# A change to a kernel

A Trainium2 kernel in Tile for eight cores. Each change is traced through the code before it is run; then its result is given, and at the end why.

## The reference

~~~python
import numpy as np
import jax
import jax.numpy as jnp
def _softmax(x, axis=-1):
    return jax.nn.softmax(x, axis=axis)
def _gelu(x):
    return jax.nn.gelu(x, approximate=True)
def _silu(x):
    return jax.nn.silu(x)
def _sigmoid(x):
    return jax.nn.sigmoid(x)
def _layernorm(x, axis=-1, eps=1e-5):
    m = jnp.mean(x, axis=axis, keepdims=True)
    v = jnp.var(x, axis=axis, keepdims=True)
    return (x - m) / jnp.sqrt(v + eps)
def _scatter_add(tgt, idx, src, axis=0):
    return tgt.at[idx].add(src)
def _segment_sum(src, seg, n):
    return jax.ops.segment_sum(src, seg, n)
kernel_name = 'mk_rec_standalone_d1_rec_40f637'
def setup_float32(seed: int = 0):
    np.random.seed(seed)
    _w = jnp.asarray
    def _rec_inputs():
        import jax
        import jax.numpy as jnp
        _rk = jax.random.key(0)
        r_x = 7.22013e-05 + 1.00017 * jax.random.normal(jax.random.fold_in(_rk, 1), (4096, 512), jnp.float32)
        return r_x
    r_x = _rec_inputs()
    def _L0_rec_setup():
        import jax, jax.numpy as jnp
        import numpy as np
        IN, H1, H2, H3, H4, OUT = (512, 2048, 2048, 1024, 512, 1)
        key = jax.random.key(0)
        ks = jax.random.split(key, 12)
        def lin(k, fan_in, fan_out):
            bound = 1.0 / np.sqrt(fan_in)
            k1, k2 = jax.random.split(k)
            W = jax.random.uniform(k1, (fan_out, fan_in), jnp.float32, -bound, bound)
            b = jax.random.uniform(k2, (fan_out,), jnp.float32, -bound, bound)
            return (W, b)
        x = jax.random.normal(ks[0], (16384, IN), jnp.float32)
        cross_w = jnp.ones((IN,), jnp.float32)
        cross_b = jnp.zeros((IN,), jnp.float32)
        W1, b1 = lin(ks[1], IN, H1)
        W2, b2 = lin(ks[2], H1, H2)
        W3, b3 = lin(ks[3], H2, H3)
        W4, b4 = lin(ks[4], H3, H4)
        Wo, bo = lin(ks[5], H4, OUT)
        return {'x': x, 'cross_w': cross_w, 'cross_b': cross_b, 'W1': W1, 'b1': b1, 'W2': W2, 'b2': b2, 'W3': W3, 'b3': b3, 'W4': W4, 'b4': b4, 'Wo': Wo, 'bo': bo}
    _L0_rec_all = _L0_rec_setup()
    _L0_rec_in = {k: v for k, v in _L0_rec_all.items() if k in ('cross_w', 'cross_b', 'W1', 'b1', 'W2', 'b2', 'W3', 'b3', 'W4', 'b4', 'Wo', 'bo', )}
    del _L0_rec_all
    return {
        "r_x": r_x,
        "L0_rec_cross_w": _L0_rec_in["cross_w"],
        "L0_rec_cross_b": _L0_rec_in["cross_b"],
        "L0_rec_W1": _L0_rec_in["W1"],
        "L0_rec_b1": _L0_rec_in["b1"],
        "L0_rec_W2": _L0_rec_in["W2"],
        "L0_rec_b2": _L0_rec_in["b2"],
        "L0_rec_W3": _L0_rec_in["W3"],
        "L0_rec_b3": _L0_rec_in["b3"],
        "L0_rec_W4": _L0_rec_in["W4"],
        "L0_rec_b4": _L0_rec_in["b4"],
        "L0_rec_Wo": _L0_rec_in["Wo"],
        "L0_rec_bo": _L0_rec_in["bo"],
    }
def reference_float32(r_x, L0_rec_cross_w, L0_rec_cross_b, L0_rec_W1, L0_rec_b1, L0_rec_W2, L0_rec_b2, L0_rec_W3, L0_rec_b3, L0_rec_W4, L0_rec_b4, L0_rec_Wo, L0_rec_bo):
    import jax
    import jax.numpy as jnp
    def _L0_rec_ref(x, cross_w, cross_b, W1, b1, W2, b2, W3, b3, W4, b4, Wo, bo):
        import jax, jax.numpy as jnp
        import numpy as np
        IN, H1, H2, H3, H4, OUT = (512, 2048, 2048, 1024, 512, 1)
        xw = x @ cross_w
        h = x * xw[:, None] + cross_b + x
        h = jax.nn.relu(h @ W1.T + b1)
        h = jax.nn.relu(h @ W2.T + b2)
        h = jax.nn.relu(h @ W3.T + b3)
        h = jax.nn.relu(h @ W4.T + b4)
        return h @ Wo.T + bo
    y = _L0_rec_ref(r_x, L0_rec_cross_w, L0_rec_cross_b, L0_rec_W1, L0_rec_b1, L0_rec_W2, L0_rec_b2, L0_rec_W3, L0_rec_b3, L0_rec_W4, L0_rec_b4, L0_rec_Wo, L0_rec_bo)
    return y
_drawn_inputs = setup_float32
def setup_float32(seed=0):
    import zlib
    import numpy as np
    out = dict(_drawn_inputs(seed))
    spreads = {'L0_rec_cross_w': (1.0, 0.2), 'L0_rec_cross_b': (0.0, 0.8)}
    factors = {'L0_rec_b1': 27.041, 'L0_rec_b2': 8.0, 'L0_rec_b3': 8.0, 'L0_rec_b4': 4.327}
    for name, (base, spread) in spreads.items():
        noise = np.random.default_rng([zlib.crc32(name.encode()), seed]).standard_normal(out[name].shape)
        drawn = base * np.exp(spread * noise) if base else spread * noise
        out[name] = jnp.asarray(drawn.astype(out[name].dtype))
    for name, factor in factors.items():
        out[name] = (out[name] * factor).astype(out[name].dtype)
    return out
def setup_inputs():
    return {k: jnp.asarray(v).astype(jnp.bfloat16) for k, v in setup_float32(0).items()}
def reference(**inputs):
    out = reference_float32(**{k: v.astype(jnp.float32) for k, v in inputs.items()})
    return jax.tree.map(lambda v: v.astype(jnp.bfloat16), out)
~~~

## The kernel

This version passes the check below. Lines that stand in the diff are not repeated here, as marked.

~~~python
from concourse import mybir
BF = mybir.dt.bfloat16
F32 = mybir.dt.float32
ACT = mybir.ActivationFunctionType
ALU = mybir.AluOpType
ET = mybir.EngineType
P = 128
T = 512
H = 256
def input_shard_spec():
    return {"r_x": (("core_a", "core_b", "hbm"), None)}
def kernel(tc, ins, outs):
    nc = tc.nc
    out = outs[0]
    x = ins["r_x"]
    W1, W2, W3, W4 = [ins["L0_rec_W%d" % i] for i in (1, 2, 3, 4)]
    with (
        tc.sbuf_pool(name="const", bufs=1) as cp,
# ... lines 19 to 25 stand in the diff
        tc.sbuf_pool(name="scl", bufs=4) as hp,
        tc.psum_pool(name="ps", bufs=8) as pp,
        tc.manual_schedule(),
    ):
        def bank(dtype=F32, n=T, p=P):
            return pp.tile([p, n], dtype, name="ps", tag="ps")
        def shared(tag):
            return (lp if tag == "left" else ip).tile([P, 5 * T], BF, name=tag, tag=tag)
        def four(t, o, n):
            return t[:, o : o + 4 * n].rearrange("p (k n) -> p k n", k=4)
        t = shared("right")
        xT = [four(t, s * 4 * H, H) for s in (0, 1)]
        w1 = []
        wlow = rp.tile([P, 8 * T], BF, name="wlow", tag="raw")
        def load_w1(r, n):
            t = four(shared("left"), 0, n) if n == T else four(wlow, 4 * r, n)
            nc.sync.dma_start_transpose(out=t, in_=W1[r : r + n, :])
            for m in range(n // P):
                w1.append(t[:, :, m * P : (m + 1) * P])
        nc.sync.dma_start_transpose(out=xT[0][:], in_=x[0:H, :])
        load_w1(0, 256)
        nc.sync.dma_start_transpose(out=xT[1][:], in_=x[H:T, :])
        load_w1(256, 256)
        load_w1(512, 256)
        load_w1(768, 256)
        load_w1(1024, 512)
        load_w1(1536, 512)
        raws = []
        for Wl, pairs in ((W2, 8), (W3, 4)):
            for i in range(pairs):
                t = rp.tile([P, 16, 2 * P], BF, name="raw", tag="raw")
                nc.sync.dma_start_transpose(out=t[:], in_=Wl[i * 256 : (i + 1) * 256, :])
                raws.append(t)
        w4 = rp.tile([P, 8, T], BF, name="w4", tag="raw")
        nc.sync.dma_start_transpose(out=w4[:], in_=W4[:, :])
        crow = cp.tile([8, P], BF, name="crow")
        nc.gpsimd.dma_start(out=crow[0:4, :], in_=ins["L0_rec_cross_w"][:].rearrange("(k p) -> k p", p=P))
        nc.gpsimd.dma_start(out=crow[4:8, :], in_=ins["L0_rec_cross_b"][:].rearrange("(k p) -> k p", p=P))
        ident = cp.tile([64, 64], BF, name="ident")
        nc.gpsimd.memset(ident[:], 1.0)
        nc.gpsimd.affine_select(
            out=ident[:], in_=ident[:], compare_op=ALU.is_equal, fill=0.0, base=0,
            pattern=[[-1, 64]], channel_multiplier=1,
        )
        prow = cp.tile([64, P], BF, name="prow")
        off = {}
        r = 0
        for n in ("b1", "b2", "b3", "b4", "Wo"):
            v = ins["L0_rec_" + n]
            src = v[:, :].flatten() if n == "Wo" else v[:]
            k = src.shape[0] // P
            nc.gpsimd.dma_start(out=prow[r : r + k, :], in_=src.rearrange("(k p) -> k p", p=P))
            off[n] = r
            r += k
        npar = r
        bo = cp.tile([1, 1], BF, name="bo")
        nc.gpsimd.dma_start(out=bo[:], in_=ins["L0_rec_bo"][:].unsqueeze(1))
        z = cp.tile([P, T], BF, name="z")
        nc.vector.memset(z[:], 0.0)
        warm = bank()
        for _ in range(6):
            nc.tensor.matmul(warm[:], lhsT=z[:, 0:P], rhs=z[:], start=True, stop=True)
        zf = cp.tile([P, 1], F32, name="zf")
        nc.scalar.activation(zf[:], z[:, 0:1], ACT.Relu)
        cps = bank(BF, 8)
        nc.tensor.transpose(cps[:], crow[:], ident[0:8, 0:8])
        cwb = cp.tile([P, 8], BF, name="cwb")
        nc.vector.tensor_copy(cwb[:], cps[:])
        cbb = cwb[:, 4:8]
        nc.tensor.matmul(warm[:, 0:H], lhsT=z[:, 0:P], rhs=z[:, 0:H], start=True, stop=True)
        cbf = cp.tile([P, 4], F32, name="cbf")
        nc.vector.tensor_copy(cbf[:], cps[:, 4:8])
        xw1 = ip.tile([P, 5 * T // 2], F32, name="right", tag="right")[:, 0:T].rearrange("p (s t) -> p s t", s=2)
        l1t = ip.tile([P, 5 * T // 2], F32, name="right", tag="right")
        h0t = shared("right")
        h0 = [four(h0t, s * 4 * H, H) for s in (0, 1)]
        def cross(s):
            xw = bank()
            for k in range(4):
                nc.tensor.matmul(xw[:, 0:H], lhsT=cwb[:, k : k + 1].to_broadcast([P, P]), rhs=xT[s][:, k, :], start=k == 0, stop=k == 3)
            return xw
        def widen(s, xw):
            nc.scalar.activation(xw1[:, s, :], xw[:, 0:H], ACT.Identity, bias=1.0)
        def scale(s, ks):
            for k in ks:
                t = hp.tile([P, H], F32, name="h0t", tag="h0t")
                nc.vector.tensor_tensor(out=t[:], in0=xw1[:, s, :], in1=xT[s][:, k, :], op=ALU.mult)
                if k:
                    nc.scalar.activation(h0[s][:, k, :], t[:], ACT.Identity, bias=cbf[:, k : k + 1])
                else:
                    nc.gpsimd.tensor_scalar(
                        out=h0[s][:, k, :], in0=t[:], scalar1=cbf[:, k : k + 1], scalar2=None, op0=ALU.add
                    )
        par = cp.tile([P, 64], F32, name="par")
        parb = cp.tile([P, 64], BF, name="parb")
        def params():
            pt = bank(BF, 64)
            nc.tensor.transpose(pt[:, :npar], prow[:npar, :], ident[:npar, :npar])
            nc.vector.tensor_copy(parb[:, :npar], pt[:, :npar])
            nc.vector.tensor_copy(par[:, :npar], pt[:, :npar])
        c1 = cp.tile([P, 2], F32, name="c1")
        def l1(j, s, rhs):
            ps = bank()
            for m in (0, 1):
                for k in range(4):
                    nc.tensor.matmul(
                        ps[:, m * H : (m + 1) * H], lhsT=w1[2 * j + m][:, k, :], rhs=rhs[s][:, k, :],
                        start=k == 0, stop=k == 3, skip_group_check=True,
                    )
            return ps
        def l1_bias():
            ps = bank(n=2)
            for m in (0, 1):
                for k in range(4):
                    nc.tensor.matmul(
                        ps[:, m : m + 1], lhsT=w1[m][:, k, :], rhs=cbb[:, k : k + 1], start=k == 0, stop=k == 3,
                        skip_group_check=True,
                    )
            return ps
        def l1_unscaled(ps, s):
            t = l1t[:, s * T : (s + 1) * T].rearrange("p (m t) -> p m t", m=2)
            nc.vector.tensor_tensor(
                out=t, in0=ps[:].rearrange("p (m t) -> p m t", m=2),
                in1=xw1[:, s : s + 1, :].to_broadcast([P, 2, H]), op=ALU.mult,
            )
            return t
        def l1_evac(src, j, s, bias):
            for m in (0, 1):
                nc.scalar.activation(
                    h1[:, 2 * j + m, s * H : (s + 1) * H], src[:, m * H : (m + 1) * H], ACT.Relu,
                    bias=bias[:, m : m + 1],
                )
        def l1_b(j):
            b = off["b1"] + 2 * j
            return par[:, b : b + 2]
        FORMS = (
            (0, 0, 1, 1, ALU.add), (1, 0, 0, 0, ALU.subtract), (0, 0, 0, 1, ALU.add), (1, 0, 1, 1, ALU.add),
# ... lines 163 to 174 stand in the diff
            def dsum_dd(self, j):
                b11, b21, b12, b22 = self.blocks(j)
                nc.vector.tensor_tensor(out=self.dd[:, j, :], in0=b11, in1=b22, op=ALU.add)
            def dsum_rest(self, j):
                b11, b21, b12, b22 = self.blocks(j)
                h, d, vec = self.h, self.d[j], nc.vector
                vec.tensor_tensor(out=d[:, 1, :], in0=b21, in1=b11, op=ALU.subtract)
                vec.tensor_tensor(out=d[:, 0, :], in0=b12, in1=b22, op=ALU.subtract)
                vec.tensor_tensor(
                    out=d[:, 2:4, :], in0=h[:, 2 * j : 2 * j + 2, 0:H], in1=h[:, 2 * j : 2 * j + 2, H:T], op=ALU.add
                )
            def dsum(self, j):
                self.dsum_dd(j)
                self.dsum_rest(j)
# ... lines 189 to 195 stand in the diff
                    (0, b[0][1], b[1][1], ALU.subtract),
                    (4, b[1][0], b[1][1], ALU.add),
# ... lines 198 to 204 stand in the diff
        dda = cp.tile([P, 8, H], BF, name="dda")
        ddb = cp.tile([P, 8, H], BF, name="ddb")
        R1.sums(da, dda)
# ... lines 208 to 240 stand in the diff
                    nc.tensor.matmul(
                        ps, lhsT=lhs[:, k, :], rhs=rhs(k), start=start and k == 0, stop=k == 3, skip_group_check=True
                    )
        def f32t(name, tag=None):
            return tp.tile([P, H], F32, name=name, tag=tag or name)
        def small(name):
            return qp.tile([P, P], F32, name=name, tag=name)
        class Pair:
            def __init__(self, ws, R, hn, i, b0):
                self.ws, self.R, self.hn = ws, R, hn
                self.lo, self.hi = 2 * i, 2 * i + 1
                self.bl, self.bh = [par[:, b0 + m : b0 + m + 1] for m in (self.lo, self.hi)]
            def mul(self, m, ps, start):
                ws, h, d, t = self.ws, self.R.h, self.R.d, self.ws.t
                lhs = {
                    1: lambda k: ws.get(0)[:, k, :], 2: lambda k: ws.get(3)[:, k, :], 3: lambda k: t[:, 2 * k, 0:P],
                    4: lambda k: t[:, 2 * k + 1, P : 2 * P], 5: lambda k: ws.get(2)[:, k, :],
                    6: lambda k: ws.get(1)[:, k, :], 7: lambda k: ws.get(4)[:, k, :],
                }[m]
                rhs = {
                    1: lambda k: self.R.dd[:, k, :], 2: lambda k: h[:, 2 * k, 0:H], 3: lambda k: d[k][:, 0, :],
                    4: lambda k: d[k][:, 1, :], 5: lambda k: h[:, 2 * k + 1, H:T], 6: lambda k: d[k][:, 2, :],
                    7: lambda k: d[k][:, 3, :],
                }[m]
                n = ws.n
                for k in range(n):
                    nc.tensor.matmul(
                        ps[:, 0:H], lhsT=lhs(k), rhs=rhs(k), start=start and k == 0, stop=k == n - 1,
                        skip_group_check=True,
                    )
            def out(self, r, c, src):
                nc.scalar.activation(
# ... lines 273 to 286 stand in the diff
                pa, pb, pc = bank(), bank(), bank()
# ... lines 288 to 294 stand in the diff
                self.out(1, 0, pb[:, 0:H])
                self.mul(3, pa, False)
                self.out(0, 1, pa[:, 0:H])
# ... lines 298 to 304 stand in the diff
                nc.scalar.copy(s2[:], pb[:, 0:H])
                work()
# ... lines 307 to 410 stand in the diff
        x1w = cross(1)
        p01 = l1(0, 1, xT)
        scale(0, (0, 1))
        widen(1, x1w)
        scale(0, (2, 3))
        scale(1, range(4))
        params()
        pb1 = l1_bias()
        b = off["b1"]
        nc.vector.tensor_tensor(out=c1[:], in0=pb1[:], in1=par[:, b : b + 2], op=ALU.add)
        r0 = l1_unscaled(p00, 0)
        l1_evac(r0.rearrange("p m t -> p (m t)"), 0, 0, c1)
        r1 = l1_unscaled(p01, 1)
        l1_evac(l1(1, 0, h0), 1, 0, l1_b(1))
        l1_evac(r1.rearrange("p m t -> p (m t)"), 0, 1, c1)
        l1_evac(l1(2, 0, h0), 2, 0, l1_b(2))
        R1.dsum(0)
        l1_evac(l1(1, 1, h0), 1, 1, l1_b(1))
        R1.dsum(1)
        l1_evac(l1(2, 1, h0), 2, 1, l1_b(2))
        R1.dsum(2)
# ... lines 432 to 505 stand in the diff
        def relu(o, i, m, eng):
            b = par[:, off["b4"] + m : off["b4"] + m + 1]
            if eng == 0:
                nc.scalar.activation(o, i, ACT.Relu, bias=b)
            else:
                nc.vector.tensor_scalar(out=o, in0=i, scalar1=b, scalar2=0.0, op0=ALU.add, op1=ALU.max)
        wo = off["Wo"]
        one = cp.tile([P, P], BF, name="one")
        nc.gpsimd.memset(one[:], 0.0)
        nc.gpsimd.memset(one[:, 0:1], 1.0)
        wo3 = cp.tile([P, P], BF, name="wo3")
        nc.gpsimd.memset(wo3[:], 0.0)
        nc.gpsimd.tensor_copy(wo3[:, 0:1], parb[:, wo + 3 : wo + 4])
        bof = cp.tile([1, 1], F32, name="bof")
        nc.gpsimd.tensor_copy(bof[:], bo[:])
        r4 = ip.tile([P, 5 * T // 2], F32, name="right", tag="right")[:, 0 : 2 * T].rearrange("p (m t) -> p m t", m=2)
        r42 = lp.tile([P, 5 * T // 2], F32, name="left", tag="left")
        zz = [[hp.tile([P, H], F32, name="zz%d%d" % (j, i), tag="h0t") for i in (0, 1)] for j in (0, 1)]
        z4 = cp.tile([P, T], BF, name="z4")
        l4 = bank()
        for k in (0, 1, 2, 3, 4, 5, 7, 6):
            nc.tensor.matmul(
                l4[:], lhsT=w4[:, k, 2 * P : 3 * P], rhs=h3[:, k, :], start=k == 0, stop=k == 6
            )
        def early():
            late()
            relu(r42[:, 0:T], l4[:], 2, 0)
            for half in (0, 1):
                nc.vector.tensor_scalar(
                    out=zz[0][half][:], in0=r42[:, half * H : (half + 1) * H], scalar1=par[:, wo + 2 : wo + 3],
                    scalar2=None, op0=ALU.mult,
                )
        seen = [0, 0]
        def weigh(m, half):
            sl = slice(half * H, (half + 1) * H)
            n = seen[half]
            seen[half] += 1
            nc.vector.scalar_tensor_tensor(
                out=z4[:, sl] if n else zz[1][half][:], in0=r4[:, m, sl], scalar=par[:, wo + m : wo + m + 1],
                in1=zz[n][half][:], op0=ALU.mult, op1=ALU.add,
            )
        Q = H // 2
        pieces = [slice(0, H), slice(H, H + Q), slice(H + Q, T)]
        h4 = [cp.tile([P, sl.stop - sl.start], BF, name="h4_%d" % i) for i, sl in enumerate(pieces)]
        def block3(i):
            sl = pieces[i]
            n = sl.stop - sl.start
            ps = bank()
            for k in range(8):
                nc.tensor.matmul(
                    ps[:, 0:n], lhsT=w4[:, k, 3 * P : 4 * P], rhs=h3[:, k, sl], start=k == 0, stop=k == 7
                )
            relu(h4[i][:], ps[:, 0:n], 3, i // 2)
        def mid():
# ... lines 560 to 566 stand in the diff
        block3(2)
        py = [bank() for _ in pieces]
        def out_z(i, first):
            sl = pieces[i]
            nc.tensor.matmul(
                py[i][:, 0 : sl.stop - sl.start], lhsT=one[:], rhs=z4[:, sl], start=first, stop=not first
            )
        def out_h(i, first):
            n = pieces[i].stop - pieces[i].start
            nc.tensor.matmul(py[i][:, 0:n], lhsT=wo3[:], rhs=h4[i][:], start=first, stop=not first)
        out_h(1, True)
        out_z(1, False)
        out_z(0, True)
        out_h(0, False)
        out_z(2, True)
        out_h(2, False)
        mine = cp.tile([1, T], BF, name="mine")
        for i in (1, 0, 2):
            sl = pieces[i]
            n = sl.stop - sl.start
            if i == 0:
                nc.scalar.activation(mine[:, sl], py[i][0:1, 0:n], ACT.Identity, bias=bof[:])
            else:
                nc.vector.tensor_scalar(out=mine[:, sl], in0=py[i][0:1, 0:n], scalar1=bof[:], scalar2=None, op0=ALU.add)
        every = cp.tile([1, 8, T], BF, name="every")
        with tc.collective(replica_groups=[list(range(8))], shared_outs=[every[:]], sems=1) as cc:
            (recv,) = cc.sems
            inc = cc.remote_dma_broadcast_einops(every[:], mine[:], remote_sem=recv, repeat="R p f -> S p R f")
            cc.wait_inc(recv, inc, acquire=[every[:]])
        nc.sync.dma_start(out=out[:, :].flatten().rearrange("(o t) -> o t", o=1), in_=every[:].rearrange("p r f -> p (r f)"))
~~~

## The check

Each version is built for the chip and then run in the instruction-level simulator with its race detector on. The run must end, and the outputs must be finite and agree with the reference within bounds. A version can fail by a data race, a semaphore race, a deadlock, NaN or inf, wrong values, a read of memory that it has not written, or a refusal by the build. The simulator fills memory that was never written with NaN and refuses most reads of bytes that still belong to an earlier tile. Tile gives a tile its slot at its first write; tiles of one tag take their slots in the order in which the code first writes them, while other ready work may be reordered; a deadlock over slots is found when the kernel is built. The race detector takes semaphore waits and drains, with what follows from them, as order. Queue order serves between TensorE's matmuls and transposes, except in the row-tile case below; on another engine it does not order a compute instruction's write after an earlier compute instruction's read, whatever the distance. It also counts as data races, when nothing orders them, two engines on one PSUM bank and 32-partition quadrant, reads included; two matmuls from different row tiles of one tiling mode into one bank and quadrant; and two Pool instructions in which different Q7 cores both read or both write the same 16 partitions, the cores being counted from each operand's start partition. A wait on an engine's compute instruction covers its earlier compute instructions. Most reads of SBUF or PSUM bytes last written under another tensor's name are refused, padding included.

## Change 1, to the kernel above

~~~diff
--- before.py
+++ after.py
@@ -19,7 +19,7 @@
         tc.sbuf_pool(name="raw", bufs=4) as rp,
         tc.sbuf_pool(name="sums", bufs=2) as sp,
         tc.sbuf_pool(name="diag", bufs=4) as gp,
-        tc.sbuf_pool(name="left", bufs=2) as lp,
+        tc.sbuf_pool(name="left", bufs=3) as lp,
         tc.sbuf_pool(name="right", bufs=4) as ip,
         tc.sbuf_pool(name="small", bufs=1) as qp,
         tc.sbuf_pool(name="tmp", bufs=2) as tp,
@@ -163,12 +163,13 @@
             (0, 1, 1, 1, ALU.subtract),
         )
         class Right:
-            def __init__(self, name, n):
-                self.h = cp.tile([P, 2 * n, T], BF, name=name)
+            def __init__(self, h):
+                self.h = h
                 self.inner = [None, None]
             def sums(self, d, dd):
                 self.d, self.dd = d, dd
-                self.src = [dd, self.h[:, ::2, 0:H]]
+            def src(self, i, k):
+                return self.d[k][:, 3, :] if i else self.dd[:, k, :]
             def blocks(self, j):
                 h = self.h
                 return h[:, 2 * j, 0:H], h[:, 2 * j + 1, 0:H], h[:, 2 * j, H:T], h[:, 2 * j + 1, H:T]
@@ -189,7 +190,7 @@
             def insum(self, i, kk, eng):
                 if not self.inner[i]:
                     self.inner[i] = shared("right")[:].rearrange("p (n k t) -> p n k t", n=5, k=4)
-                b = [[self.src[i][:, 2 * kk + r, c * P : (c + 1) * P] for c in (0, 1)] for r in (0, 1)]
+                b = [[self.src(i, 2 * kk + r)[:, c * P : (c + 1) * P] for c in (0, 1)] for r in (0, 1)]
                 for n, l, r, op in (
                     (2, b[0][0], b[1][1], ALU.add),
                     (1, b[1][0], b[0][0], ALU.subtract),
@@ -198,7 +199,7 @@
                     (3, b[0][0], b[0][1], ALU.add),
                 ):
                     eng.tensor_tensor(out=self.inner[i][:, n, kk, :], in0=l, in1=r, op=op)
-        R1 = Right("h1", 8)
+        R1 = Right(cp.tile([P, 16, T], BF, name="h1"))
         h1 = R1.h
         da = [cp.tile([P, 4, H], BF, name="da%d" % j) for j in range(8)]
         db = [cp.tile([P, 4, H], BF, name="db%d" % j) for j in range(8)]
@@ -208,33 +209,32 @@
         class WSums:
             def __init__(self, t):
                 self.t, self.n = t, t.shape[1] // 2
-                self.s, self.s03 = None, {}
+                self.s = {}
                 self.a = [[t[:, c::2, r * P : (r + 1) * P] for c in (0, 1)] for r in (0, 1)]
             def sum(self, n, eng):
-                if n in (0, 3):
-                    self.s03[n] = gp.tile([P, 8, P], BF, name="s%d" % n, tag="s%d" % n)
-                elif not self.s:
-                    self.s = sp.tile([P, 3, 8, P], BF, name="ws", tag="ws")
+                pool = gp if n in (0, 4) else sp
+                self.s[n] = pool.tile([P, 8, P], BF, name="s%d" % n, tag="s%d" % n)
                 f = FORMS[n]
                 eng.tensor_tensor(out=self.get(n), in0=self.a[f[0]][f[1]], in1=self.a[f[2]][f[3]], op=f[4])
             def get(self, n):
-                t = self.s03[n][:] if n in (0, 3) else self.s[:, {1: 0, 2: 1, 4: 2}[n]]
-                return t[:, : self.n, :]
+                return self.s[n][:, : self.n, :]
         class Inner:
             def __init__(self, i, wa, wb):
                 self.i = i
                 self.s = shared("left")[:].rearrange("p (n k m) -> p n k m", n=5, k=4)
-                self.a = [[w.s03[3 * i][:, c::2, :] for c in (0, 1)] for w in (wa, wb)]
+                self.w = wa, wb
+            @property
+            def a(self):
+                return [[w.s[4 * self.i][:, c::2, :] for c in (0, 1)] for w in self.w]
             def sum(self, n, eng):
                 f = FORMS[n]
                 eng.tensor_tensor(out=self.s[:, n], in0=self.a[f[0]][f[1]], in1=self.a[f[2]][f[3]], op=f[4])
             def mul(self, R, n, ps, start):
-                S, D, B = self.s, R.inner[self.i], R.src[self.i]
-                lhs = [S[:, 0], self.a[0][0], S[:, 2], S[:, 3], self.a[1][1], S[:, 1], S[:, 4]]
+                S, D = self.s, R.inner[self.i]
                 lhs = {1: S[:, 0], 2: S[:, 3], 3: self.a[0][0], 4: self.a[1][1], 5: S[:, 2], 6: S[:, 1], 7: S[:, 4]}[n]
                 rhs = {
-                    1: lambda k: D[:, 2, k, :], 2: lambda k: B[:, 2 * k, 0:P], 3: lambda k: D[:, 0, k, :],
-                    4: lambda k: D[:, 1, k, :], 5: lambda k: B[:, 2 * k + 1, P:H], 6: lambda k: D[:, 3, k, :],
+                    1: lambda k: D[:, 2, k, :], 2: lambda k: R.src(self.i, 2 * k)[:, 0:P], 3: lambda k: D[:, 0, k, :],
+                    4: lambda k: D[:, 1, k, :], 5: lambda k: R.src(self.i, 2 * k + 1)[:, P:H], 6: lambda k: D[:, 3, k, :],
                     7: lambda k: D[:, 4, k, :],
                 }[n]
                 for k in range(4):
@@ -273,14 +273,16 @@
                     self.hn[:, self.hi if r else self.lo, c * H : (c + 1) * H], src, ACT.Relu,
                     bias=self.bh if r else self.bl,
                 )
-            def last(self, pa, pb, vu, vy):
+            def last_u(self, pb, v, work):
                 self.mul(7, pb, False)
                 u = f32t("u", "uy")
-                nc.vector.tensor_tensor(out=u[:], in0=vu[:], in1=pb[:, 0:H], op=ALU.add)
+                nc.vector.tensor_tensor(out=u[:], in0=v[:], in1=pb[:, 0:H], op=ALU.add)
                 self.out(0, 0, u[:])
+                work()
+            def last_y(self, pa, v):
                 self.mul(6, pa, False)
                 y = f32t("y", "uy")
-                nc.vector.tensor_tensor(out=y[:], in0=vy[:], in1=pa[:, 0:H], op=ALU.add)
+                nc.vector.tensor_tensor(out=y[:], in0=v[:], in1=pa[:, 0:H], op=ALU.add)
                 self.out(1, 1, y[:])
             def plain(self, work, mid=None):
                 vec = nc.vector
@@ -288,7 +290,7 @@
                 q = self.start(pa, pb, work[0])
                 work[1]()
                 self.mul(1, pc, True)
-                v = f32t("v", "vy")
+                v = f32t("v")
                 vec.tensor_tensor(out=v[:], in0=pc[:, 0:H], in1=q[:], op=ALU.subtract)
                 work[2]()
                 self.mul(4, pb, False)
@@ -298,7 +300,8 @@
                 work[3]()
                 if mid:
                     mid()
-                self.last(pa, pb, v, v)
+                self.last_u(pb, v, work[4])
+                self.last_y(pa, v)
             def start(self, pa, pb, work):
                 self.mul(2, pb, True)
                 s2 = f32t("s2")
@@ -307,104 +310,106 @@
                 self.mul(5, pa, True)
                 s5 = f32t("s5")
                 nc.scalar.copy(s5[:], pa[:, 0:H])
-                q = f32t("q", "vu")
+                q = f32t("q")
                 nc.vector.tensor_tensor(out=q[:], in0=s2[:], in1=s5[:], op=ALU.add)
                 return q
-            def first(self, work, M, N):
-                vec, act, R = nc.vector, nc.scalar, self.R
+            def first(self, work, M, K):
+                act, R = nc.scalar, self.R
                 def add(o, a, b, op=ALU.add):
-                    vec.tensor_tensor(out=o, in0=a, in1=b, op=op)
+                    nc.vector.tensor_tensor(out=o, in0=a, in1=b, op=op)
                 pa, pb = bank(), bank()
-                ibm, iam, ic = [bank()[:, 0:H] for _ in range(3)]
-                ibm, iam, icn, icm = ibm[:, 0:P], iam[:, 0:P], ic[:, 0:P], ic[:, P:H]
-                m1n, vim = f32t("m1"), small("vim")
-                if N:
-                    ibn, ian = [bank()[:, 0:P] for _ in range(2)]
-                    s2, s2n, vin = f32t("s2"), f32t("s2"), small("vin")
-                    self.mul(5, pa, True)
-                    q = f32t("s5")
-                    act.copy(q[:], pa[:, 0:H])
-                    work[0]()
+                q = self.start(pa, pb, work[0])
+                ib, ia, ic = [bank()[:, 0:P] for _ in range(3)]
+                c2, c5, qi, vi, w = [small(n + "m") for n in ("c2", "c5", "qi", "vi", "w")]
+                v, m1, m7 = f32t("v"), f32t("m1"), None
+                M.mul(R, 2, ib, True)
+                act.copy(c2[:], ib)
+                M.mul(R, 5, ia, True)
+                act.copy(c5[:], ia)
+                add(qi[:], c2[:], c5[:])
+                M.mul(R, 1, ic, True)
+                add(vi[:], ic, qi[:], ALU.subtract)
+                M.mul(R, 4, ib, False)
+                act.copy(m1[:, 0:P], ib)
+                M.mul(R, 3, ia, False)
+                add(v[:, P:H], ia, q[:, P:H], ALU.subtract)
+                add(w[:], vi[:], q[:, 0:P], ALU.subtract)
+                work[1]()
+                self.mul(4, pb, False)
+                self.out(1, 0, pb[:, 0:H])
+                M.mul(R, 7, ib, False)
+                add(v[:, 0:P], w[:], ib)
+                if K:
+                    kb, ka, kc = ic, bank()[:, 0:P], pb[:, 0:P]
+                    c2, c5, qi, vk, w = [small(n + "k") for n in ("c2", "c5", "qi", "vi", "w")]
+                    m7, u = f32t("m7"), f32t("u", "uy")
+                    K.mul(R, 2, kb, True)
+                    act.copy(c2[:], kb)
+                    K.mul(R, 5, ka, True)
+                    act.copy(c5[:], ka)
+                    work[2]()
+                    add(qi[:], c2[:], c5[:])
+                    K.mul(R, 1, kc, True)
+                    add(vk[:], kc, qi[:], ALU.subtract)
+                    K.mul(R, 4, kb, False)
+                    act.copy(m7[:, 0:P], kb)
+                    K.mul(R, 3, ka, False)
+                    add(u[:, P:H], v[:, P:H], ka)
+                    add(w[:], v[:, 0:P], vk[:])
                 else:
-                    q = self.start(pa, pb, work[0])
-                vu = f32t("v", "vy") if not N else f32t("vu")
-                inn = ([(N, ibn, ian, icn, vin, "n")] if N else []) + [(M, ibm, iam, icm, vim, "m")]
-                tmp = []
-                for I, ib, ia, ic, vi, n in inn:
-                    c2, c5, qi = [small(x + n) for x in ("c2", "c5", "qi")]
-                    I.mul(R, 2, ib, True)
-                    act.copy(c2[:], ib)
-                    I.mul(R, 5, ia, True)
-                    act.copy(c5[:], ia)
-                    tmp.append((qi, c2, c5))
-                for qi, c2, c5 in tmp:
-                    add(qi[:], c2[:], c5[:])
-                for (I, ib, ia, ic, vi, n), t in zip(inn, tmp):
-                    I.mul(R, 1, ic, True)
-                    add(vi[:], ic, t[0][:], ALU.subtract)
-                if N:
-                    N.mul(R, 4, ibn, False)
-                    act.copy(s2n[:, 0:P], ibn)
-                    N.mul(R, 3, ian, False)
-                    act.copy(s2[:, P:H], ian)
-                M.mul(R, 4, ibm, False)
-                act.copy(m1n[:, 0:P], ibm)
-                M.mul(R, 3, iam, False)
-                add(vu[:, P:H], iam, q[:, P:H], ALU.subtract)
-                w = small("w")
-                add(w[:], vim[:], q[:, 0:P], ALU.subtract)
-                work[1]()
-                self.mul(4, pb, bool(N))
-                if N:
-                    N.mul(R, 7, ibn, False)
-                    add(s2[:, 0:P], vin[:], ibn)
-                    c21 = f32t("c21")
-                    add(c21[:], s2[:], pb[:, 0:H])
-                    self.out(1, 0, c21[:])
-                    N.mul(R, 6, ian, False)
-                    add(s2n[:, P:H], vin[:], ian)
-                else:
-                    self.out(1, 0, pb[:, 0:H])
-                M.mul(R, 7, ibm, False)
-                add(vu[:, 0:P], w[:], ibm)
-                M.mul(R, 6, iam, False)
-                add(m1n[:, P:H], vim[:], iam)
-                vy = vu
-                if N:
-                    vy = f32t("vy")
-                    add(vy[:], vu[:], s2[:], ALU.subtract)
-                work[2]()
+                    work[2]()
                 self.mul(3, pa, False)
                 self.out(0, 1, pa[:, 0:H])
-                work[3]()
-                self.last(pa, pb, vu, vy)
-                return m1n, s2n if N else None
-            def second(self, work, m1, s2):
-                vec, act = nc.vector, nc.scalar
+                M.mul(R, 6, ia, False)
+                if K:
+                    work[3]()
+                    add(m1[:, P:H], vi[:], ia)
+                    K.mul(R, 7, kb, False)
+                    add(u[:, 0:P], w[:], kb)
+                    self.out(0, 0, u[:])
+                    K.mul(R, 6, ka, False)
+                    add(m7[:, P:H], vk[:], ka)
+                    work[4]()
+                else:
+                    add(m1[:, P:H], vi[:], ia)
+                    work[3]()
+                    self.last_u(pb, v, work[4])
+                self.last_y(pa, v)
+                return m1, m7
+            def second(self, work, m1, m7):
+                vec = nc.vector
                 pa, pb = bank(), bank()
-                if s2:
-                    s5, vu, vy, c21 = f32t("s5"), f32t("vu"), f32t("vy"), f32t("c21")
+                v = f32t("v")
+                if m7:
+                    s2, s5, q, u = f32t("s2"), f32t("s5"), f32t("q"), f32t("u", "uy")
                     self.mul(5, pa, True)
-                    act.copy(s5[:], pa[:, 0:H])
+                    nc.scalar.copy(s5[:], pa[:, 0:H])
                     work[0]()
-                    vec.tensor_tensor(out=vu[:], in0=m1[:], in1=s5[:], op=ALU.subtract)
-                    vec.tensor_tensor(out=vy[:], in0=vu[:], in1=s2[:], op=ALU.subtract)
-                    work[1]()
-                    self.mul(4, pb, True)
-                    vec.tensor_tensor(out=c21[:], in0=s2[:], in1=pb[:, 0:H], op=ALU.add)
-                    self.out(1, 0, c21[:])
-                else:
-                    q = self.start(pa, pb, work[0])
-                    vu = vy = f32t("v", "vy")
-                    vec.tensor_tensor(out=vu[:], in0=m1[:], in1=q[:], op=ALU.subtract)
+                    self.mul(2, pb, True)
+                    nc.scalar.copy(s2[:], pb[:, 0:H])
+                    vec.tensor_tensor(out=q[:], in0=s2[:], in1=s5[:], op=ALU.add)
+                    vec.tensor_tensor(out=v[:], in0=m1[:], in1=q[:], op=ALU.subtract)
+                    vec.tensor_tensor(out=u[:], in0=v[:], in1=m7[:], op=ALU.add)
+                    self.mul(3, pa, False)
+                    self.out(0, 1, pa[:, 0:H])
+                    self.out(0, 0, u[:])
                     work[1]()
                     self.mul(4, pb, False)
                     self.out(1, 0, pb[:, 0:H])
-                work[2]()
-                self.mul(3, pa, False)
-                self.out(0, 1, pa[:, 0:H])
-                work[3]()
-                self.last(pa, pb, vu, vy)
+                    for g in (2, 3, 4):
+                        work[g]()
+                else:
+                    q = self.start(pa, pb, work[0])
+                    vec.tensor_tensor(out=v[:], in0=m1[:], in1=q[:], op=ALU.subtract)
+                    work[1]()
+                    self.mul(4, pb, False)
+                    self.out(1, 0, pb[:, 0:H])
+                    work[2]()
+                    self.mul(3, pa, False)
+                    self.out(0, 1, pa[:, 0:H])
+                    work[3]()
+                    self.last_u(pb, v, work[4])
+                self.last_y(pa, v)
         x0w = cross(0)
         widen(0, x0w)
         p00 = l1(0, 0, xT)
@@ -432,74 +437,78 @@
         W = [WSums(r) for r in raws] + [WSums(w4[:, :, 0 : 2 * P])]
         def sums(*ws):
             return lambda: [W[x].sum(n, nc.vector) for x, n in ws if x < 13]
+        R1.insum(0, 0, nc.gpsimd)
         W[0].sum(4, nc.gpsimd)
         for j in range(3, 8):
             for half in (0, 1):
                 l1_evac(l1(j, half, h0), j, half, l1_b(j))
             if j < 7:
                 R1.dsum(j)
+            if j in (3, 5):
+                R1.insum(0, j // 2, nc.gpsimd)
             if j == 5:
                 sums((0, 3), (0, 2))()
             if j > 5:
-                sums((0, 6 * (j - 6) % 5))()
-        R2, R3 = Right("h2", 8), Right("h3", 4)
+                sums((j - 6, 0))()
+        R2, R3 = Right(cp.tile([P, 16, T], BF, name="h2")), Right(h1[:, 0:8, :])
         R2.sums(db, ddb)
         R3.sums(da, dda)
         none = lambda: None
-        M = N = rest = None
+        rest = K = None
+        M = Inner(0, W[0], W[1])
+        M.sum(3, nc.vector)
+        M.sum(2, nc.vector)
+        M.sum(0, nc.gpsimd)
+        def S(w, n):
+            return lambda: w < 13 and W[w].sum(n, nc.vector)
+        def I(R, i, kk):
+            return lambda: R.insum(i, kk, nc.vector)
+        def D(x):
+            if x == 0:
+                return [lambda: R1.dsum_dd(7), I(R1, 0, 3), lambda: R1.dsum_rest(7)]
+            if x == 8:
+                return [lambda: R2.dsum_dd(7), I(R2, 0, 3), lambda: R2.dsum_rest(7), I(R2, 1, 3)]
+            return [lambda: R2.dsum(x - 1) if x < 8 else R3.dsum(x - 9)]
+        def N(n):
+            return lambda: nxt[1].sum(n, nc.vector)
+        plan = {
+            0: [D(0), [S(0, 1), S(1, 3)], [S(1, 2)], [], [S(1, 1)]],
+            1: [D(1) + [S(2, 0), S(3, 0)], [S(2, 3)], [S(2, 2)], [S(2, 1), I(R1, 1, 0), I(R1, 1, 1)], []],
+            2: [D(2) + [S(4, 0)], [S(3, 3)], [S(3, 2)], [I(R1, 1, 2), S(3, 1)], []],
+            3: [D(3) + [S(5, 0)], [S(4, 3), I(R1, 1, 3)], [S(4, 2)], [I(R2, 0, 0), I(R2, 1, 0)], [N(4), N(1)]],
+        }
+        for x in (4, 6, 8, 10):
+            plan[x] = [
+                [S(x + 2, 0)] + D(x) + [S(x, 1)], [S(x + 3, 0)], [S(x + 1, 2)], [S(x + 1, 3)], [S(x + 1, 1), S(x + 2, 3)],
+            ]
+            plan[x + 1] = [
+                [S(x + 2, 2)] + D(x + 1) + ([I(R2, 0, x // 2 - 1)] if x < 8 else []),
+                [I(R2, 1, x // 2 - 1)] if x < 8 else [], [N(4), N(1)] if x < 10 else [S(12, 1)], [], [],
+            ]
         for x in range(12):
             R, Rn, i, bn = (R1, R2, x, "b2") if x < 8 else (R2, R3, x - 8, "b3")
             p = Pair(W[x], R, Rn.h, i, off[bn])
-            one, deep = x > 1 and x % 2 == 0, x >= 8
-            def w0():
-                if x == 0:
-                    R1.dsum(7)
-                    sums((1, 0))()
-                elif x == 8:
-                    R2.insum(1, 3, nc.vector)
-                    R2.dsum_dd(7)
-                    R2.insum(0, 3, nc.vector)
-                    R2.dsum_rest(7)
-                else:
-                    Rn.dsum(i - 1)
-                    if x == 1:
-                        for kk in range(4):
-                            R1.insum(0, kk, nc.vector)
-                    elif one and Rn is R2:
-                        R2.insum(0, i // 2 - 1, nc.vector)
-                if x < 11:
-                    sums((x + 2, 0))()
-                if x in (7, 9):
-                    sums((x + 2, 3))()
-            def w1():
-                if one and deep:
-                    N.sum(4, nc.vector)
-                    N.sum(1, nc.vector)
-                if 3 not in W[x + 1].s03:
-                    sums((x + 1, 3))()
-            def w2():
-                sums((x + 1, 2))()
-                if Rn is R2 and x % 2 and x > 1:
-                    R2.insum(1, i // 2 - 1, nc.vector)
-            work = [w0, w1, w2, sums((x + 1, 1))]
-            if one:
+            work = [lambda g=g: [f() for f in plan[x][g]] for g in range(5)]
+            if x % 2 == 0:
                 M.sum(4, nc.gpsimd)
                 M.sum(1, nc.gpsimd)
-            W[x + 1].sum(4, nc.gpsimd)
-            if x < 2:
-                p.plain(work)
-            elif one:
-                rest = p.first(work, M, N)
+                for w in (1, 2) if x == 0 else (x + 2, x + 3):
+                    if w < 13:
+                        W[w].sum(4, nc.gpsimd)
+                rest = p.first(work, M, K)
             else:
+                nxt = None
+                if x < 11:
+                    nxt = [Inner(0, W[x + 1], W[x + 2]), Inner(1, W[x + 1], W[x + 2]) if x > 2 else None]
                 p.second(work, *rest)
-            if x % 2 and x < 11:
-                M, N = Inner(0, W[x + 1], W[x + 2]), None
-                if x > 6:
-                    N = Inner(1, W[x + 1], W[x + 2])
-                for n in (3, 2, 0):
-                    for I in (N, M):
-                        if I:
-                            I.sum(n, nc.gpsimd)
+                if nxt:
+                    M, K = nxt
+                    for Z in nxt:
+                        if Z:
+                            for n in (2, 3, 0):
+                                Z.sum(n, nc.gpsimd)
+                if x == 1:
+                    W[3].sum(4, nc.gpsimd)
         def late():
             R3.dsum(3)
         h3 = R3.h
@@ -560,7 +569,7 @@
             weigh(1, 0)
             weigh(0, 1)
             block3(1)
-        Pair(W[12], R3, r4, 0, off["b4"]).plain([early, none, none, none], mid)
+        Pair(W[12], R3, r4, 0, off["b4"]).plain([early, none, none, none, none], mid)
         weigh(0, 0)
         weigh(1, 1)
         block3(0)
~~~

### Trace

1. Hunks in order.
 - Pool `left` goes from 2 to 3 slots.
 - `Right` takes `h` as an argument, and `src(i, k)` returns `dd[:, k]` for i=0 and `d[k][:, 3]` for i=1. `insum` uses it.
 - `WSums.s` becomes a dict: s0 and s4 in `diag` (4 slots each), s1, s2, s3 in `sums` (2 slots each).
 - `Inner` i=1 now factors s4 in place of s3.
 - `last` is split into `last_u` and `last_y`; `plain`, `first` and `second` are rewritten, with K taking over product 7.
 - R3 lives in `h1[:, 0:8]`; the work lists become `plan`; `plain` takes five work items.

2. Space. `left` grows by 5·512·2 = 5120 bytes. `sums` goes from 2·6144 to 3·2·2048, both 12288. `diag` is unchanged at two tags. `small` goes from nine tags to ten, +512. `tmp` keeps seven 1 KiB tags (uy, v, s2, s5, q, m1, m7). The old h3 of 8192 bytes is gone. The total falls, so space closes.

3. Does R3 overwrite h1 too early? `R3.h` is written by `out` from x=8. The last readers of h1 are products 2 and 5 of x=7, issued before. The view belongs to the same tile, so Tile's tracked write-after-read holds. `R3.dsum(x - 9)` at x=9, 10, 11 gives j=0, 1, 2, and `late` gives j=3. `da` and `dda` were last read by R1 at x=7. Closed.

4. Are sums ready when read?
 - x=0: M needs s0 of W0 and W1, both made at j=6 and j=7.
 - x=1: `plan[1]` makes s0 of W2 and W3 before the new M sums.
 - x=3: K's `N(4)` reads s4 of W4 and W5, made at x=2; M's s0 come from `S(4, 0)` at x=2 and `S(5, 0)` at x=3.
 - x=9: s4 of W10 and W11 were made at x=8, s0 of W10 at x=8 and of W11 in `plan[8][1]`.
 - W12: s0 and s3 in `plan[10]`, s2 and s1 in `plan[11]`, s4 at x=10. `w < 13` drops W13.

5. Can slots lock? For s4, W4 and W5 at x=2 replace W0 and W1, whose product 7 is issued by then; W8 and W9 at x=6 replace W4 and W5, last read by K at x=4. For s0, `S(7, 0)` at x=4 replaces W3, last read by M at x=2. For s3, W6 in `plan[4][4]` replaces W4, read by product 2 at the start of x=4. For s2, W6 in `plan[5][0]` replaces W4. For s1, W4 in `plan[4][0]` replaces W2. In `left`, the order begins with two W1 tiles, M0, M2, K4, M4, K6, M6: M2 and K4 take the W1 slots, M4 takes M0's, and K6 takes M2's after x=2. In `right`, R1's two and R2's two inner tiles replace xT, xw1, l1t and h0. No cycle appears.

6. Inner right-hand sums. `R1.insum(0, 0)` needs dd 0 and 1, made before; kk=1 at j=3 follows `dsum(3)`, kk=2 at j=5 follows `dsum(5)`, kk=3 follows `dsum_dd(7)`. For R2, kk=0 at x=3 follows `dsum(1)` and `dsum(2)`; kk=1 at x=5 and kk=2 at x=7 follow `dsum(3)` and `dsum(5)`; kk=3 is in `D(8)` with `dsum_rest(7)` before i=1. `start` calls `work[0]` before `M.mul`. Closed.

7. PSUM in `first`. It holds pa, pb, ib, ia, ic and, with K, ka: six of eight banks. K reuses `kb = ic` after vi has been read, and `kc = pb[:, 0:P]` after `self.out(1, 0, pb[:, 0:H])`. The Trainium skill says a first matmul of a group clears the written-bits over the whole bank and quadrants and overwrites its outputs. So `K.mul(R, 1, kc, True)` destroys the left half of pb's sum. Is that sum still wanted? This goes to the next steps.

8. The algebra of a pair. From `mul` and the `dsum` lines: M1=(A11+A22)(B11+B22), M2=(A21+A22)B11, M3=A11(B12−B22), M4=A22(B21−B11), M5=(A11+A12)B22, M6=(A21−A11)(B11+B12), M7=(A12−A22)(B21+B22). The top-left block is M1+M4−M5+M7. In `plain`, q = M2+M5 and v = M1−q; pb holds M2+M4, then +M7; `u = v + pb` gives M1−M5+M4+M7. Correct. `last_y` gives v + (M5+M3+M6) = M1−M2+M3+M6, correct.

9. `first` without K, x=0 and x=2. vi = m1−m2−m5; `v[:, 0:P]` = vi − q + (m2+m4+m7), and `v[:, P:H]` = (m5+m3) − q. So v = M1−M2−M5 over both halves. `last_u` adds pb = M2+M4+M7. m1 receives m2+m4 and vi+m5+m3+m6, the second pair's M1. Correct; `second` with `m7` None matches `plain`.

10. `first` with K, from x=4 (`Inner(1, ...) if x > 2` at x=3 sets it). v is again M1−M2−M5. The lines are `add(u[:, P:H], v[:, P:H], ka)`, with ka = m5+m3 of M7, then `add(w[:], v[:, 0:P], vk[:])` and `add(u[:, 0:P], w[:], kb)`, the top-left of M7. Hence u = M1−M2−M5+M7. Is M2+M4 added elsewhere? pb held it, but only `out(1, 0, ...)` reads it; then kc overwrites half of it. `self.out(0, 0, u[:])` sends u to the ReLU with only the bias. The term M2+M4 is missing.

11. `second` with m7, x=5. v = m1 − (s2+s5) = M1−M2−M5, `u = v + m7` = M1−M2−M5+M7, and `out(0, 0, u[:])` comes before `self.mul(4, pb, False)`. pb reaches only block (1, 0). The same M2+M4 is missing.

12. Size of the error. M2+M4 is the whole pre-activation of the lower-left block, A21·B11+A22·B21, comparable to the wanted value. It is lost for the low row and first 256 columns of pairs 4 to 7 in layer 2 and of all four pairs 8 to 11 in layer 3. Half of the samples on each core go through it, and layer 4 and `Wo` carry it to the output. It is finite, with no rounding-level excuse.

13. Forecast: the sums, slots and banks traced give no race, unwritten read or cycle; the run should end, and finite outputs should differ from the reference, on every schedule, because the K paths omit M2+M4 from the top-left block.

Verdict before the run: it gives wrong values (chance of passing: 3 in 100).

### Result

The version gave wrong values.

~~~text
AssertionError: relative error 8.507206e-01 > 2e-2
assert 0.8507206131853682 < 0.02
~~~

## Trying a fix

Steps 10 and 11 found this fault. The relative error 8.507206e-01 against 2e-2 reflects the missing M2+M4 in `u` on both K paths. A repair can add `pb` before `kc` overwrites its left half, and in `second` after `self.mul(4, pb, False)`.

~~~diff
--- before.py
+++ after.py
@@ -350,4 +350,5 @@
                     work[2]()
                     add(qi[:], c2[:], c5[:])
+                    add(u[:], v[:], pb[:, 0:H])
                     K.mul(R, 1, kc, True)
                     add(vk[:], kc, qi[:], ALU.subtract)
@@ -355,6 +356,6 @@
                     act.copy(m7[:, 0:P], kb)
                     K.mul(R, 3, ka, False)
-                    add(u[:, P:H], v[:, P:H], ka)
-                    add(w[:], v[:, 0:P], vk[:])
+                    add(u[:, P:H], u[:, P:H], ka)
+                    add(w[:], u[:, 0:P], vk[:])
                 else:
                     work[2]()
@@ -393,8 +394,9 @@
                     self.mul(3, pa, False)
                     self.out(0, 1, pa[:, 0:H])
-                    self.out(0, 0, u[:])
                     work[1]()
                     self.mul(4, pb, False)
                     self.out(1, 0, pb[:, 0:H])
+                    vec.tensor_tensor(out=u[:], in0=u[:], in1=pb[:, 0:H], op=ALU.add)
+                    self.out(0, 0, u[:])
                     for g in (2, 3, 4):
                         work[g]()
~~~

Both K paths now form M1−M5+M4+M7, while `v` stays M1−M2−M5 for `last_y`. No tile or bank is added. Product 1 of K must wait for the Vector read of `pb`, which waits only for earlier work, so no cycle arises. The two in-place sums on `u` are tracked. The remaining risk is rounding: the nested bfloat16 sums of product 7 were hidden by the large error and could press on the 2e-2 bound. Chance of passing: 88 in 100.

The patched version passed the check.

The pass bears out that adding `pb` on the two `K` paths restores the values, and shows that rounding stayed within 2e-2; that each path needed it follows from the algebra of steps 10 and 11. The patched version was not run on a chip. The patch cures the fault. In `second`, the (0, 0) output no longer goes out before product 4, and in `first`, product 1 of `K` waits for one more Vector read. A separate bank for `kc` with a later addition of `pb` is another place to mend `first`. No run tested either hunk alone.

## Why change 1 failed

The rule is the identity of the seven products, which comes from the code: the top-left block is M1+M4−M5+M7, so a base that subtracts M2 must get it back, and M4 must be added. In the passing kernel `last` added `pb` to `vu`: M4+M7 to M1−M5 where `N` existed, and M2+M4+M7 to M1−M2−M5 elsewhere. A chip would be harmed too: the instructions compute the wrong sum.

The trace in hindsight. Steps 10 and 11 decided it, on the identity that step 8 gave; step 9 cleared the branch without `K`. The overwrite of half of `pb` through `kc` in step 7 is not a fault by itself: the patched version keeps it after adding the sum to `u`.

Step 3 is false in "`da` and `dda` were last read by R1 at x=7": `dda` is last read at x=6, by the inner products through `src`, because `second` issues no product 1; only `da` is read at x=7. This does not alter the outcome.

The failing version was itself built and ran to the comparison of values, so no deadlock over slots was found, as step 5 expected. The patched version adds no tile and leaves the sums, slots and views of steps 2 to 6 alone, and it passed with the race detector on, which bears out their conclusions.

To carry over. When a rewrite splits Strassen products between accumulators and saved tiles, expand every output block symbolically in each branch, and check that a partial sum held in a PSUM bank reaches every block that needs it, added or saved before a new group overwrites it.
